# A change to a kernel

A Trainium2 kernel in Tile for eight cores. Each change is traced through the code before it is run; then its result is given, and at the end why.

## The inputs

From the reference program:

~~~python
kernel_name = 'mk_flamingo_gated_d1_seqx_r4_d8b72b'
~~~

The reference program's inputs, by name, type and shape, before any split over the cores:

~~~text
x: bfloat16 [8, 512, 256]
ctx_1024: bfloat16 [8, 1024, 256]
g_xattn: bfloat16 [1]
g_ffn: bfloat16 [1]
L0_xattn_cos: bfloat16 [1024, 32]
L0_xattn_sin: bfloat16 [1024, 32]
L0_xattn_ln_lat_g: bfloat16 [256]
L0_xattn_ln_lat_b: bfloat16 [256]
L0_xattn_ln_ctx_g: bfloat16 [256]
L0_xattn_ln_ctx_b: bfloat16 [256]
L0_xattn_Wq: bfloat16 [256, 1024]
L0_xattn_Wkv: bfloat16 [256, 2048]
L0_xattn_Wo: bfloat16 [1024, 256]
L0_xattn_bo: bfloat16 [256]
L0_ffn_router_w: bfloat16 [64, 256]
L0_ffn_correction_bias: bfloat16 [64]
L0_ffn_up_w: bfloat16 [64, 256, 128]
L0_ffn_down_w: bfloat16 [64, 128, 256]
L0_ffn_shared_up_w: bfloat16 [256, 512]
L0_ffn_shared_down_w: bfloat16 [512, 256]
~~~

## The kernel

This version passes the check below.

~~~python
from contextlib import ExitStack
import concourse.bass as bass
import concourse.tile as tile
from concourse import mybir
from concourse.masks import make_identity
F32 = mybir.dt.float32
BF = mybir.dt.bfloat16
ACT = mybir.ActivationFunctionType
ALU = mybir.AluOpType
AX = mybir.AxisListType
PSUM = bass.MemoryType.PSUM
DRAM = bass.MemoryType.DRAM
CLIP = 11.0
E_LO = 2.789468092868925e-10
EPS = 1e-5
def input_shard_spec():
    b = ("core_a", "core_b", "hbm")
    return {"x": (b, None, None), "ctx_1024": (b, None, None)}
def kernel(tc, ins, outs):
    nc = tc.nc
    V, S, G, T, SY = nc.vector, nc.scalar, nc.gpsimd, nc.tensor, nc.sync
    out = outs[0]
    def after(ins_, dep):
        tc.add_manual_dep(ins_.ins, dep.ins.name,
                          mybir.DependencyInfo(mybir.DependencyClass.Sync, mybir.DependencyReason.DATA),
                          reason="pace the load")
    es = ExitStack()
    con = es.enter_context(tc.tile_pool(name="con", bufs=1))
    pp = es.enter_context(tc.tile_pool(name="pp", bufs=2, space=PSUM))
    dr = es.enter_context(tc.tile_pool(name="dr", bufs=1, space=DRAM))
    eb = ExitStack()
    pb = eb.enter_context(tc.tile_pool(name="pb", bufs=1, side="right"))
    wb = eb.enter_context(tc.tile_pool(name="wb", bufs=2, side="right"))
    ea = ExitStack()
    pa = ea.enter_context(tc.tile_pool(name="pa", bufs=1))
    wa = ea.enter_context(tc.tile_pool(name="wa", bufs=2))
    idf = con.tile([128, 128], F32, name="idf")
    idb = con.tile([128, 128], BF, name="idb")
    make_identity(nc, idf[:])
    G.tensor_copy(idb[:], idf[:])
    mhalf = con.tile([128, 4], F32, name="mhalf")
    V.memset(mhalf[:], -0.5)
    warm = con.tile([128, 2], F32, name="warm")
    S.activation(warm[:], mhalf[:, 0:2], ACT.Exp)
    sgn = con.tile([128, 1], F32, name="sgn")
    for r in range(4):
        V.memset(sgn[r * 32:(r + 1) * 32, :], -1.0 if r % 2 == 0 else 1.0)
    ctx = pa.tile([128, 8, 256], BF, name="ctx")
    x = pa.tile([128, 4, 256], BF, name="x")
    wkv = pa.tile([128, 2, 2048], BF, name="wkv")
    wq = pa.tile([128, 2, 1024], BF, name="wq")
    wo = con.tile([128, 8, 256], BF, name="wo")
    cs = pa.tile([128, 2, 8, 32], BF, name="cs")
    lnp = pa.tile([128, 4, 2], BF, name="lnp")
    gts = con.tile([128, 2], BF, name="gts")
    bo = pa.tile([128, 256], BF, name="bo")
    rw = con.tile([64, 256], BF, name="rw")
    cbias = con.tile([128, 64], BF, name="cbias")
    upw = con.tile([128, 64, 2, 128], BF, name="upw")
    dnw = con.tile([128, 64, 256], BF, name="dnw")
    suw = con.tile([128, 2, 512], BF, name="suw")
    sdw = con.tile([128, 4, 256], BF, name="sdw")
    cin = ins["ctx_1024"][0, :, :].rearrange("(p i) d -> p i d", i=8)
    for c in range(4):
        SY.dma_start(out=ctx[:, 2 * c:2 * c + 2, :], in_=cin[:, 2 * c:2 * c + 2, :])
    S.dma_start(out=cs[:, 0], in_=ins["L0_xattn_cos"][:, :].rearrange("(p i) d -> p i d", i=8))
    S.dma_start(out=cs[:, 1], in_=ins["L0_xattn_sin"][:, :].rearrange("(p i) d -> p i d", i=8))
    S.dma_start(out=x[:], in_=ins["x"][0, :, :].rearrange("(p i) d -> p i d", i=4))
    for j, nm in enumerate(("ln_ctx_g", "ln_ctx_b", "ln_lat_g", "ln_lat_b")):
        G.dma_start(out=lnp[:, j, :], in_=ins["L0_xattn_" + nm][:].rearrange("(p h) -> p h", h=2))
    wkvv = ins["L0_xattn_Wkv"][:, :].rearrange("(p h) c -> p h c", h=2)
    wqv = ins["L0_xattn_Wq"][:, :].rearrange("(p h) c -> p h c", h=2)
    SY.dma_start(out=wkv[:, :, 0:512], in_=wkvv[:, :, 0:512])
    SY.dma_start(out=wq[:, :, 0:512], in_=wqv[:, :, 0:512])
    SY.dma_start(out=wkv[:, :, 1024:1536], in_=wkvv[:, :, 1024:1536])
    SY.dma_start(out=wkv[:, :, 512:1024], in_=wkvv[:, :, 512:1024])
    SY.dma_start(out=wkv[:, :, 1536:2048], in_=wkvv[:, :, 1536:2048])
    SY.dma_start(out=wq[:, :, 512:1024], in_=wqv[:, :, 512:1024])
    SY.dma_start(out=gts[:, 0:1], in_=ins["g_xattn"][None, :].to_broadcast([128, 1]))
    SY.dma_start(out=gts[:, 1:2], in_=ins["g_ffn"][None, :].to_broadcast([128, 1]))
    SY.dma_start(out=bo[:], in_=ins["L0_xattn_bo"][None, :].to_broadcast([128, 256]))
    def late_loads():
        SY.dma_start(out=cbias[:], in_=ins["L0_ffn_correction_bias"][None, :].to_broadcast([128, 64]))
        SY.dma_start(out=rw[:], in_=ins["L0_ffn_router_w"][:, :])
        SY.dma_start(out=wo[:], in_=ins["L0_xattn_Wo"][:, :].rearrange("(k p) c -> p k c", p=128))
        SY.dma_start(out=suw[:], in_=ins["L0_ffn_shared_up_w"][:, :].rearrange("(p h) c -> p h c", h=2))
        SY.dma_start(out=sdw[:], in_=ins["L0_ffn_shared_down_w"][:, :].rearrange("(k p) c -> p k c", p=128))
    def load_experts(c, dep):
        e0 = c * 8
        a = G.dma_start(out=upw[:, e0:e0 + 8],
                        in_=ins["L0_ffn_up_w"][e0:e0 + 8].rearrange("e (p h) c -> p e h c", h=2))
        b = G.dma_start(out=dnw[:, e0:e0 + 8], in_=ins["L0_ffn_down_w"][e0:e0 + 8].rearrange("e p c -> p e c"))
        after(a, dep)
        after(b, dep)
    def ln_stats(pool, src, tiles, nm):
        n = len(tiles)
        st = pool.tile([128, n, 6], F32, name=nm + "st")
        mv = pool.tile([128, n, 2], F32, name=nm + "mv")
        for k, i in enumerate(tiles):
            V.bn_stats(st[:, k, :], src[:, i, :])
        for k in range(n):
            V.bn_aggr(mv[:, k, :], st[:, k, :])
        return mv
    ln32 = pa.tile([128, 4, 2], F32, name="ln32")
    chat = pa.tile([128, 8, 256], BF, name="chat")
    ctxT = pa.tile([128, 2, 1024], BF, name="ctxT")
    latT = pa.tile([128, 2, 512], BF, name="latT")
    cs4 = pa.tile([128, 2, 8, 4, 32], BF, name="cs4")
    for c in range(2):
        for r in range(4):
            S.copy(cs4[:, c, :, r, :], cs[:, c])
    csT = pa.tile([128, 2, 1024], BF, name="csT")
    def cs_half(c, half):
        pt = pp.tile([128, 512], BF, name="pt", tag="gen")
        for i in range(4):
            T.transpose(pt[:, i * 128:(i + 1) * 128], cs4[:, c, half * 4 + i].rearrange("p r d -> p (r d)"), idb[:])
        dst = csT[:, c, half * 512:(half + 1) * 512]
        if c == 0:
            S.copy(dst, pt[:])
        else:
            S.activation(dst, pt[:], ACT.Identity, scale=sgn[:, 0:1])
    for q in range(4):
        tl = (2 * q, 2 * q + 1)
        mv = ln_stats(pa, ctx, tl, f"c{q}")
        ve = pa.tile([128, 2], F32, name=f"cve{q}")
        V.tensor_scalar(ve[:], mv[:, :, 1], EPS, None, ALU.add)
        rs = pa.tile([128, 2], F32, name=f"crs{q}")
        G.tensor_tensor(rs[:], ve[:], mhalf[:, 0:2], ALU.pow)
        if q == 0:
            V.tensor_copy(ln32[:], lnp[:])
        for k, i in enumerate(tl):
            V.tensor_scalar(chat[:, i, :], ctx[:, i, :], mv[:, k, 0:1], rs[:, k:k + 1], ALU.subtract, ALU.mult)
        pt = pp.tile([128, 2, 256], BF, name="pt", tag="gen")
        for h in range(2):
            for k, i in enumerate(tl):
                T.transpose(pt[:, h, k * 128:(k + 1) * 128], chat[:, i, h::2], idb[:])
            S.activation(ctxT[:, h, q * 256:(q + 1) * 256], pt[:, h, :], ACT.Identity,
                         bias=ln32[:, 1, h:h + 1], scale=ln32[:, 0, h:h + 1])
    mv = ln_stats(pa, x, range(4), "x")
    ve = pa.tile([128, 4], F32, name="xve")
    V.tensor_scalar(ve[:], mv[:, :, 1], 1.0 + EPS, EPS * EPS, ALU.mult, ALU.add)
    rs = pa.tile([128, 4], F32, name="xrs")
    G.tensor_tensor(rs[:], ve[:], mhalf[:], ALU.pow)
    xhat = pa.tile([128, 4, 256], BF, name="xhat")
    for i in range(4):
        V.tensor_scalar(xhat[:, i, :], x[:, i, :], mv[:, i, 0:1], rs[:, i:i + 1], ALU.subtract, ALU.mult)
    def lat_half(h):
        pt = pp.tile([128, 512], BF, name="pt", tag="gen")
        for i in range(4):
            T.transpose(pt[:, i * 128:(i + 1) * 128], xhat[:, i, h::2], idb[:])
        S.activation(latT[:, h, :], pt[:], ACT.Identity, bias=ln32[:, 3, h:h + 1], scale=ln32[:, 2, h:h + 1])
    th = con.tile([128, 2], F32, name="th")
    vv = pb.tile([128, 8, 16, 65], BF, name="vv")
    G.memset(vv[:, :, :, 64:65], 1.0)
    kT = pb.tile([128, 8, 1024], BF, name="kT")
    qT = pb.tile([128, 8, 512], BF, name="qT")
    attnT = [con.tile([128, 8, 256], BF, name=f"attnT{i}") for i in range(2)]
    from concourse.mybir import EngineType as ET
    es.enter_context(tc.manual_schedule(engines={ET.PE, ET.Activation, ET.DVE}))
    rot = [0]
    def ptile(nm):
        rot[0] += 1
        if rot[0] % 3 == 0:
            return pp.tile([128, 512], F32, name=nm, tag="y", bufs=1)
        return pp.tile([128, 512], F32, name=nm, tag="gen")
    def vpiece(c, st):
        pv = ptile("pv")
        for h in range(2):
            T.matmul(pv[:], ctxT[:, h, st * 128:(st + 1) * 128], wkv[:, h, 1024 + c * 512:1024 + (c + 1) * 512],
                     start=(h == 0), stop=(h == 1))
        dst = vv[:, st, c * 8:(c + 1) * 8, 0:64]
        s_ = pv[:].rearrange("p (a b) -> p a b", b=64)
        if st % 2 == 0:
            S.copy(dst, s_)
        else:
            V.tensor_copy(dst, s_)
    krs = {}
    def kpiece(p, c):
        if c == 0:
            krs[p] = wa.tile([128, 1024], BF, name="kr")
        kr = krs[p]
        pk = ptile("pk")
        for h in range(2):
            T.matmul(pk[:], wkv[:, h, p * 128:(p + 1) * 128], ctxT[:, h, c * 512:(c + 1) * 512],
                     start=(h == 0), stop=(h == 1))
        S.copy(kr[:, c * 512:(c + 1) * 512], pk[:])
        if c == 1:
            ks = wa.tile([128, 1024], BF, name="ks")
            krs[p] = (kr, ks)
            for b in range(4):
                o = b ^ 1
                SY.dma_start(out=ks[b * 32:(b + 1) * 32, :], in_=kr[o * 32:(o + 1) * 32, :])
    def qpiece(p, hf):
        pq = ptile("pq") if hf == 0 else pp.tile([128, 512], F32, name="pq", tag="gen")
        n0 = hf * 256
        for h in range(2):
            T.matmul(pq[:, 0:256], wq[:, h, p * 128:(p + 1) * 128], latT[:, h, n0:n0 + 256], start=(h == 0), stop=(h == 1))
        V.tensor_copy(qT[:, p, n0:n0 + 256], pq[:, 0:256])
    def rope1(p):
        t1 = wa.tile([128, 1024], BF, name="t1")
        V.tensor_tensor(t1[:], krs[p][0][:], csT[:, 0, :], ALU.mult)
        krs[p] = (t1, krs[p][1])
    def rope2(p):
        t1, ks = krs[p]
        t2 = wa.tile([128, 1024], BF, name="t2")
        dep = V.tensor_tensor(t2[:], ks[:], csT[:, 1, :], ALU.mult)
        load_experts(p, dep)
        V.tensor_tensor(kT[:, p, :], t1[:], t2[:], ALU.add)
    sc_, pe_, pc_, av_, at_ = {}, {}, {}, {}, {}
    def dec(g):
        return g // 32, (g // 4) % 8, g % 4
    def qk(g):
        hf, p, u = dec(g)
        sc = pp.tile([128, 2, 2, 256], F32, name="sc", tag="sc")
        for s2 in range(2):
            st = 2 * u + s2
            for hh in range(2):
                a = hh * 64
                T.matmul(sc[:, hh, s2, :], kT[a:a + 64, p, st * 128:(st + 1) * 128],
                         qT[a:a + 64, p, hf * 256:hf * 256 + 256], start=True, stop=True)
        pe = wb.tile([128, 2, 2, 256], BF, name="pe", bufs=3)
        S.activation(pe[:], sc[:], ACT.Exp, bias=-CLIP, scale=0.125)
        pe_[g] = pe
    def clip(g):
        pc = wb.tile([128, 2, 2, 256], BF, name="pc", bufs=4)
        V.tensor_scalar(pc[:], pe_.pop(g)[:], 1.0, E_LO, ALU.min, ALU.max)
        pc_[g] = pc
    def avm(g):
        hf, p, u = dec(g)
        if u == 0:
            av_[0] = pp.tile([128, 2, 2, 65], F32, name="av", tag="av", bufs=1)
        av, pc = av_[0], pc_.pop(g)
        for s2 in range(2):
            for hh in range(2):
                for nt in range(2):
                    T.matmul(av[:, hh, nt, :], pc[:, hh, s2, nt * 128:(nt + 1) * 128],
                             vv[:, 2 * u + s2, 2 * p + hh, :], start=(u + s2 + hh + nt == 0),
                             stop=(u == 3 and s2 == 1), skip_group_check=True)
        if u == 3:
            rc = wb.tile([128, 2, 2, 1], F32, name="rc")
            V.reciprocal(rc[:], av[:, :, :, 64:65])
            attn = wb.tile([128, 2, 2, 64], BF, name="attn")
            V.tensor_tensor(attn[:].rearrange("p n h d -> p h n d"), av[:, :, :, 0:64],
                            rc[:].to_broadcast([128, 2, 2, 64]), ALU.mult)
            at_[g] = attn
    def fin(g):
        hf, p, u = dec(g)
        attn = at_.pop(g)
        pt = pp.tile([128, 256], BF, name="pta", tag="gen")
        for nt in range(2):
            T.transpose(pt[:, nt * 128:(nt + 1) * 128], attn[:, nt].rearrange("p h d -> p (h d)"), idb[:])
        V.tensor_copy(attnT[hf][:, p, :], pt[:])
    kpiece(0, 0)
    kpiece(0, 1)
    kpiece(1, 0)
    kpiece(1, 1)
    for c in range(2):
        for half in range(2):
            cs_half(c, half)
    rope1(0)
    lat_half(0)
    lat_half(1)
    vpiece(0, 0)
    vpiece(0, 1)
    qpiece(0, 0)
    vpiece(0, 2)
    rope2(0)
    vpiece(0, 3)
    late_loads()
    S.activation(th[:], gts[:], ACT.Tanh)
    xb = con.tile([128, 4, 256], F32, name="xb")
    def make_xb():
        tbo = pa.tile([128, 256], F32, name="tbo")
        V.tensor_scalar(tbo[:], bo[:], th[:, 0:1], None, ALU.mult)
        V.tensor_tensor(xb[:], x[:], tbo[:].unsqueeze(1).to_broadcast([128, 4, 256]), ALU.add)
    fills = {}
    def put(slot, *fs):
        fills.setdefault(slot, []).extend(fs)
    put(0, lambda: vpiece(0, 4), lambda: rope1(1), lambda: vpiece(0, 5))
    put(1, lambda: vpiece(0, 6), lambda: qpiece(1, 0), lambda: rope2(1))
    put(2, lambda: vpiece(0, 7))
    for p in range(2, 8):
        s0 = 4 * (p - 2) + (1 if p == 2 else 0)
        put(s0, lambda p=p: kpiece(p, 0))
        put(s0 + 1, lambda p=p: kpiece(p, 1))
        put(s0 + 2, lambda p=p: qpiece(p, 0), lambda p=p: rope1(p))
        put(4 * p - 2, lambda p=p: rope2(p))
    for i, s0 in enumerate((3, 7, 7, 11, 11, 15, 15, 19)):
        put(s0, lambda i=i: vpiece(1, i))
    for p in range(8):
        put(25 + p, lambda p=p: qpiece(p, 1))
    put(27, make_xb)
    x1 = con.tile([128, 4, 256], F32, name="x1")
    rT = con.tile([128, 2, 64], F32, name="rT")
    xTb = [con.tile([128, 2, 256], BF, name=f"xTb{i}") for i in range(2)]
    cBs = {}
    def trans(hf, pool, pf):
        if hf == 0:
            rwf = pf.tile([64, 256], F32, name="rwf")
            V.tensor_copy(rwf[:], rw[:])
            pt = pp.tile([128, 2, 64], F32, name="ptr", tag="gen")
            for h in range(2):
                T.transpose(pt[:, h, :], rwf[:, h::2], idf[0:64, 0:64])
            V.tensor_copy(rT[:], pt[:])
        mv1 = pf.tile([128, 2, 2], F32, name=f"mv1{hf}")
        st1 = pf.tile([128, 2, 6], F32, name=f"st1{hf}")
        vt = pf.tile([128, 2], F32, name=f"vt{hf}")
        frs = pf.tile([128, 2], F32, name=f"frs{hf}")
        po = [None, None]
        def wo_(nt):
            po[nt] = pp.tile([128, 256], F32, name="po", tag="gen")
            for k in range(8):
                T.matmul(po[nt][:], attnT[hf][:, k, nt * 128:(nt + 1) * 128], wo[:, k, :], start=(k == 0), stop=(k == 7))
        def x1_(nt):
            V.scalar_tensor_tensor(x1[:, 2 * hf + nt, :], po[nt][:], th[:, 0:1], xb[:, 2 * hf + nt, :], ALU.mult, ALU.add)
        def bn_(nt):
            V.bn_stats(st1[:, nt, :], x1[:, 2 * hf + nt, :])
        wo_(0)
        yield
        x1_(0)
        wo_(1)
        yield
        bn_(0)
        x1_(1)
        yield
        V.bn_aggr(mv1[:, 0, :], st1[:, 0, :])
        bn_(1)
        V.bn_aggr(mv1[:, 1, :], st1[:, 1, :])
        V.tensor_scalar(vt[:], mv1[:, :, 1], EPS, None, ALU.add)
        G.tensor_tensor(frs[:], vt[:], mhalf[:, 0:2], ALU.pow)
        yield
        xn = pf.tile([128, 2, 256], F32, name="xn", tag="xn")
        for i in range(2):
            V.tensor_scalar(xn[:, i, :], x1[:, 2 * hf + i, :], mv1[:, i, 0:1], frs[:, i:i + 1],
                            ALU.subtract, ALU.mult)
        yield
        xTf = pf.tile([128, 2, 256], F32, name="xTf", tag="xTf")
        pt = pp.tile([128, 2, 256], F32, name="ptf", tag="gen")
        for h in range(2):
            for i in range(2):
                T.transpose(pt[:, h, i * 128:(i + 1) * 128], xn[:, i, h::2], idf[:])
        yield
        S.copy(xTf[:], pt[:])
        V.tensor_copy(xTb[hf][:], pt[:])
        yield
        plg = pp.tile([128, 2, 64], F32, name="plg", tag="gen")
        for i in range(2):
            for h in range(2):
                T.matmul(plg[:, i, :], xTf[:, h, i * 128:(i + 1) * 128], rT[:, h, :], start=(h == 0), stop=(h == 1))
        tl = lambda n, *sh, dt=F32: pf.tile([128, *sh], dt, name=n, tag="r_" + n)
        sco = tl("sco", 2, 64)
        S.activation(sco[:], plg[:], ACT.Exp, scale=-1.0)
        yield
        sfc = tl("sfc", 2, 64)
        V.tensor_scalar(sco[:], sco[:], 1.0, None, ALU.add)
        V.reciprocal(sco[:, 0, :], sco[:, 0, :])
        yield
        V.reciprocal(sco[:, 1, :], sco[:, 1, :])
        V.tensor_tensor(sfc[:], sco[:], cbias[:].unsqueeze(1).to_broadcast([128, 2, 64]), ALU.add)
        yield
        a = sfc[:].rearrange("p i (g e) -> p (i g) e", e=8)
        t8 = tl("t8", 16, 8)
        for k in range(16):
            V.max(t8[:, k, :], a[:, k, :])
            if k % 6 == 5:
                yield
        gs = tl("gs", 2, 8)
        V.tensor_tensor(gs[:].rearrange("p i g -> p (i g)"), t8[:, :, 0], t8[:, :, 1], ALU.add)
        g8 = tl("g8", 2, 8)
        yield
        for i in range(2):
            V.max(g8[:, i, :], gs[:, i, :])
        gm = tl("gm", 2, 8)
        V.tensor_tensor(gm[:], gs[:], g8[:, :, 3:4].to_broadcast([128, 2, 8]), ALU.is_ge)
        yield
        msk = tl("msk", 2, 64)
        V.tensor_tensor(msk[:].rearrange("p i (g e) -> p (i g) e", e=8), a,
                        gm[:].rearrange("p i g -> p (i g)").unsqueeze(2).to_broadcast([128, 16, 8]), ALU.mult)
        m8, rp = tl("m8", 2, 8), tl("rep", 2, 64)
        for i in range(2):
            V.max(m8[:, i, :], msk[:, i, :])
        yield
        for i in range(2):
            V.match_replace(rp[:, i, :], m8[:, i, :], msk[:, i, :], -1e30)
        w = tl("w", 2, 64)
        V.tensor_tensor(w[:], rp[:], msk[:], ALU.is_lt)
        yield
        V.tensor_tensor(w[:], w[:], sco[:], ALU.mult)
        ws = tl("ws", 2)
        V.tensor_reduce(ws[:], w[:], AX.X, ALU.add)
        yield
        V.tensor_scalar(ws[:], ws[:], 1e-20, 0.4, ALU.add, ALU.mult)
        wr = tl("wr", 2, 1)
        V.reciprocal(wr[:, :, 0], ws[:])
        cmb = tl("cmb", 2, 64, dt=BF)
        V.tensor_tensor(cmb[:], w[:], wr[:].to_broadcast([128, 2, 64]), ALU.mult)
        yield
        pc = pp.tile([64, 256], BF, name="pcT", tag="gen")
        for i in range(2):
            T.transpose(pc[:, i * 128:(i + 1) * 128], cmb[:, i, :], idb[:])
        yield
        cT = con.tile([64, 256], BF, name=f"cT{hf}")
        V.tensor_copy(cT[:], pc[:])
        cd = dr.tile([64, 256], BF, name=f"cd{hf}")
        SY.dma_start(out=cd[:], in_=cT[:])
        cB = pool.tile([128, 64, 256], BF, name=f"cB{hf}")
        cBs[hf] = cB
        for c in range(8):
            SY.dma_start(out=cB[:, c * 8:(c + 1) * 8, :],
                         in_=cd[c * 8:(c + 1) * 8, :].unsqueeze(0).to_broadcast([128, 8, 256]))
    NE = 68
    class Ffn:
        def __init__(self, hf, work, blocks, tag, ytag, lag):
            self.hf, self.work, self.blocks, self.tag, self.lag = hf, work, blocks, tag, lag
            self.y = pp.tile([128, 2, 256], F32, name=f"y{hf}", tag=ytag, bufs=1)
            self.j = 0
            self.hs = {}
        def up(self, j):
            hf, bl = self.hf, self.blocks[j]
            n = len(bl)
            sc = pp.tile([128, n, 256], F32, name=f"u{hf}", tag=self.tag)
            for k, b in enumerate(bl):
                for h in range(2):
                    wt = suw[:, h, b * 128:(b + 1) * 128] if b < 4 else upw[:, b - 4, h, :]
                    T.matmul(sc[:, k, :], wt, xTb[hf][:, h, :], start=(h == 0), stop=(h == 1))
            r = self.work.tile([128, n, 256], BF, name=f"r{hf}")
            S.activation(r[:], sc[:], ACT.Relu)
            hh = self.work.tile([128, n, 256], BF, name=f"hh{hf}")
            if bl[0] < 4:
                V.tensor_tensor(hh[:], r[:], r[:], ALU.mult)
            else:
                q = self.work.tile([128, n, 256], BF, name=f"q{hf}")
                V.tensor_tensor(q[:], r[:], r[:], ALU.mult)
                V.tensor_tensor(hh[:], q[:], cBs[hf][:, bl[0] - 4:bl[0] - 4 + n, :], ALU.mult)
            self.hs[j] = hh
        def down(self, j):
            hh = self.hs.pop(j)
            for k, b in enumerate(self.blocks[j]):
                wt = sdw[:, b, :] if b < 4 else dnw[:, b - 4, :]
                for i in range(2):
                    T.matmul(self.y[:, i, :], hh[:, k, i * 128:(i + 1) * 128], wt,
                             start=(b == 0 and i == 0), stop=(b == NE - 1), skip_group_check=True)
        def step(self):
            nj = len(self.blocks)
            j = self.j
            if j >= nj + self.lag:
                return False
            if j < nj:
                self.up(j)
            if j >= self.lag:
                self.down(j - self.lag)
            self.j += 1
            return True
        def finish(self):
            while self.step():
                pass
            hf = self.hf
            yo = con.tile([128, 512], BF, name=f"yo{hf}")
            V.scalar_tensor_tensor(yo[:], self.y[:].rearrange("p a b -> p (a b)"), th[:, 1:2],
                                   x1[:, 2 * hf:2 * hf + 2, :].rearrange("p a b -> p (a b)"), ALU.mult, ALU.add)
            return yo
    def emit(hf, yo, ev):
        with tc.collective(replica_groups=[list(range(8))], shared_outs=[ev[:]], sems=1) as cc:
            (recv,) = cc.sems
            inc = cc.remote_dma_broadcast_einops(ev[:], yo[:], remote_sem=recv, repeat="R p f -> S p R f")
            cc.wait_inc(recv, inc, acquire=[ev[:]])
        SY.dma_start(out=out[:, :, :].rearrange("r (p i) d -> p r (i d)", i=4)[:, :, hf * 512:(hf + 1) * 512],
                     in_=ev[:])
    LAG = 2
    st = {}
    seqA = {}
    for s in (45, 49):
        seqA[s] = 1
    for s in range(57, 64):
        seqA[s] = 1
    for g in range(64):
        if g == 34:
            ea.close()
            ef = ExitStack()
            pf = ef.enter_context(tc.tile_pool(name="pf", bufs=1, reuse_waits="tile"))
            wf = ef.enter_context(tc.tile_pool(name="wf", bufs=3, reuse_waits="tile"))
            st["t"] = trans(0, pf, pf)
        qk(g)
        if g >= 1:
            clip(g - 1)
        for f in fills.get(g, ()):
            f()
        if g >= LAG:
            avm(g - LAG)
            if g % 4 == 2 and g > 4:
                fin(g - LAG - 1)
        if g >= 35 and st["t"]:
            next(st["t"], None)
        for _ in range(seqA.get(g, 0)):
            if "f" not in st:
                st["f"] = Ffn(0, wf, [[2 * j, 2 * j + 1] for j in range(34)], "gen", "y", 2)
            st["f"].step()
    fA = st["f"]
    clip(63)
    avm(62)
    fA.step()
    avm(63)
    fA.step()
    fin(63)
    eb.close()
    eg = ExitStack()
    pg = eg.enter_context(tc.tile_pool(name="pg", bufs=1, side="right", reuse_waits="tile"))
    wg = eg.enter_context(tc.tile_pool(name="wg", bufs=3, side="right", reuse_waits="tile"))
    for _ in trans(1, pg, pf):
        fA.step()
    yoA = fA.finish()
    evA = pg.tile([128, 8, 512], BF, name="evA", tag="ev")
    emit(0, yoA, evA)
    bl = [list(range(4 * j, 4 * j + 4)) for j in range(16)] + [[64, 65], [66], [67]]
    fB = Ffn(1, wg, bl, "sc", "av", 2)
    yoB = fB.finish()
    evB = pg.tile([128, 8, 512], BF, name="evB", tag="ev")
    emit(1, yoB, evB)
    eg.close()
    ef.close()
    es.close()
~~~

## The check

Each version is built for the chip and then run in the instruction-level simulator with its race detector on. The run must end, and the outputs must be finite and agree with the reference within bounds. A version can fail by a data race, a semaphore race, a deadlock, NaN or inf, wrong values, a read of memory that it has not written, or a refusal by the build. The simulator fills memory that was never written with NaN and refuses most reads of bytes that still belong to an earlier tile. Tile gives a tile its slot at its first write; tiles of one tag take their slots in the order in which the code first writes them, while other ready work may be reordered; a deadlock over slots is found when the kernel is built.

## Change 1, to the kernel above

~~~diff
--- before.py
+++ after.py
@@ -42,6 +42,9 @@
     V.memset(mhalf[:], -0.5)
     warm = con.tile([128, 2], F32, name="warm")
     S.activation(warm[:], mhalf[:, 0:2], ACT.Exp)
+    kT = pb.tile([128, 8, 1024], BF, name="kT")
+    zw = kT[:, 0, 0:512]
+    V.memset(zw, 0.0)
     sgn = con.tile([128, 1], F32, name="sgn")
     for r in range(4):
         V.memset(sgn[r * 32:(r + 1) * 32, :], -1.0 if r % 2 == 0 else 1.0)
@@ -92,6 +95,8 @@
         b = G.dma_start(out=dnw[:, e0:e0 + 8], in_=ins["L0_ffn_down_w"][e0:e0 + 8].rearrange("e p c -> p e c"))
         after(a, dep)
         after(b, dep)
+    from concourse.mybir import EngineType as ET
+    es.enter_context(tc.manual_schedule(engines={ET.PE, ET.Activation, ET.DVE}))
     def ln_stats(pool, src, tiles, nm):
         n = len(tiles)
         st = pool.tile([128, n, 6], F32, name=nm + "st")
@@ -116,34 +121,43 @@
             T.transpose(pt[:, i * 128:(i + 1) * 128], cs4[:, c, half * 4 + i].rearrange("p r d -> p (r d)"), idb[:])
         dst = csT[:, c, half * 512:(half + 1) * 512]
         if c == 0:
-            S.copy(dst, pt[:])
+            V.tensor_copy(dst, pt[:])
         else:
             S.activation(dst, pt[:], ACT.Identity, scale=sgn[:, 0:1])
-    for q in range(4):
-        tl = (2 * q, 2 * q + 1)
-        mv = ln_stats(pa, ctx, tl, f"c{q}")
+    lst = {}
+    def stats(q):
+        mv = ln_stats(pa, ctx, (2 * q, 2 * q + 1), f"c{q}")
         ve = pa.tile([128, 2], F32, name=f"cve{q}")
         V.tensor_scalar(ve[:], mv[:, :, 1], EPS, None, ALU.add)
         rs = pa.tile([128, 2], F32, name=f"crs{q}")
         G.tensor_tensor(rs[:], ve[:], mhalf[:, 0:2], ALU.pow)
-        if q == 0:
-            V.tensor_copy(ln32[:], lnp[:])
-        for k, i in enumerate(tl):
+        lst[q] = (mv, rs)
+    def hat(q):
+        mv, rs = lst[q]
+        for k in range(2):
+            i = 2 * q + k
             V.tensor_scalar(chat[:, i, :], ctx[:, i, :], mv[:, k, 0:1], rs[:, k:k + 1], ALU.subtract, ALU.mult)
+    def ctx_tr(q):
         pt = pp.tile([128, 2, 256], BF, name="pt", tag="gen")
         for h in range(2):
-            for k, i in enumerate(tl):
-                T.transpose(pt[:, h, k * 128:(k + 1) * 128], chat[:, i, h::2], idb[:])
+            for k in range(2):
+                T.transpose(pt[:, h, k * 128:(k + 1) * 128], chat[:, 2 * q + k, h::2], idb[:])
+        for h in range(2):
             S.activation(ctxT[:, h, q * 256:(q + 1) * 256], pt[:, h, :], ACT.Identity,
                          bias=ln32[:, 1, h:h + 1], scale=ln32[:, 0, h:h + 1])
-    mv = ln_stats(pa, x, range(4), "x")
-    ve = pa.tile([128, 4], F32, name="xve")
-    V.tensor_scalar(ve[:], mv[:, :, 1], 1.0 + EPS, EPS * EPS, ALU.mult, ALU.add)
-    rs = pa.tile([128, 4], F32, name="xrs")
-    G.tensor_tensor(rs[:], ve[:], mhalf[:], ALU.pow)
+    xst = {}
+    def x_stats():
+        mv = ln_stats(pa, x, range(4), "x")
+        ve = pa.tile([128, 4], F32, name="xve")
+        V.tensor_scalar(ve[:], mv[:, :, 1], 1.0 + EPS, EPS * EPS, ALU.mult, ALU.add)
+        rs = pa.tile([128, 4], F32, name="xrs")
+        G.tensor_tensor(rs[:], ve[:], mhalf[:], ALU.pow)
+        xst[0] = (mv, rs)
     xhat = pa.tile([128, 4, 256], BF, name="xhat")
-    for i in range(4):
-        V.tensor_scalar(xhat[:, i, :], x[:, i, :], mv[:, i, 0:1], rs[:, i:i + 1], ALU.subtract, ALU.mult)
+    def x_hat():
+        mv, rs = xst[0]
+        for i in range(4):
+            V.tensor_scalar(xhat[:, i, :], x[:, i, :], mv[:, i, 0:1], rs[:, i:i + 1], ALU.subtract, ALU.mult)
     def lat_half(h):
         pt = pp.tile([128, 512], BF, name="pt", tag="gen")
         for i in range(4):
@@ -152,11 +166,8 @@
     th = con.tile([128, 2], F32, name="th")
     vv = pb.tile([128, 8, 16, 65], BF, name="vv")
     G.memset(vv[:, :, :, 64:65], 1.0)
-    kT = pb.tile([128, 8, 1024], BF, name="kT")
     qT = pb.tile([128, 8, 512], BF, name="qT")
     attnT = [con.tile([128, 8, 256], BF, name=f"attnT{i}") for i in range(2)]
-    from concourse.mybir import EngineType as ET
-    es.enter_context(tc.manual_schedule(engines={ET.PE, ET.Activation, ET.DVE}))
     rot = [0]
     def ptile(nm):
         rot[0] += 1
@@ -189,7 +200,7 @@
             krs[p] = (kr, ks)
             for b in range(4):
                 o = b ^ 1
-                SY.dma_start(out=ks[b * 32:(b + 1) * 32, :], in_=kr[o * 32:(o + 1) * 32, :])
+                (SY if b % 2 == 0 else G).dma_start(out=ks[b * 32:(b + 1) * 32, :], in_=kr[o * 32:(o + 1) * 32, :])
     def qpiece(p, hf):
         pq = ptile("pq") if hf == 0 else pp.tile([128, 512], F32, name="pq", tag="gen")
         n0 = hf * 256
@@ -250,14 +261,34 @@
         for nt in range(2):
             T.transpose(pt[:, nt * 128:(nt + 1) * 128], attn[:, nt].rearrange("p h d -> p (h d)"), idb[:])
         V.tensor_copy(attnT[hf][:, p, :], pt[:])
+    pz = pp.tile([128, 512], F32, name="pz", tag="y", bufs=1)
+    for i in range(9):
+        T.matmul(pz[:], zw[:, 0:128], zw, start=True, stop=True)
+    S.copy(ln32[:, 0:2], lnp[:, 0:2])
+    stats(0)
+    stats(1)
+    hat(0)
+    ctx_tr(0)
+    stats(2)
+    hat(1)
+    ctx_tr(1)
     kpiece(0, 0)
+    stats(3)
+    hat(2)
+    ctx_tr(2)
+    hat(3)
+    ctx_tr(3)
     kpiece(0, 1)
+    x_stats()
+    S.copy(ln32[:, 2:4], lnp[:, 2:4])
+    cs_half(0, 0)
+    cs_half(0, 1)
     kpiece(1, 0)
+    cs_half(1, 0)
+    cs_half(1, 1)
     kpiece(1, 1)
-    for c in range(2):
-        for half in range(2):
-            cs_half(c, half)
     rope1(0)
+    x_hat()
     lat_half(0)
     lat_half(1)
     vpiece(0, 0)
@@ -409,33 +440,35 @@
             SY.dma_start(out=cB[:, c * 8:(c + 1) * 8, :],
                          in_=cd[c * 8:(c + 1) * 8, :].unsqueeze(0).to_broadcast([128, 8, 256]))
     NE = 68
+    pools = {}
     class Ffn:
-        def __init__(self, hf, work, blocks, tag, ytag, lag):
-            self.hf, self.work, self.blocks, self.tag, self.lag = hf, work, blocks, tag, lag
+        def __init__(self, hf, steps, ytag, lag):
+            self.hf, self.blocks, self.lag = hf, steps, lag
             self.y = pp.tile([128, 2, 256], F32, name=f"y{hf}", tag=ytag, bufs=1)
             self.j = 0
             self.hs = {}
         def up(self, j):
-            hf, bl = self.hf, self.blocks[j]
+            hf, (bl, tag, pool) = self.hf, self.blocks[j]
+            work = pools[pool]
             n = len(bl)
-            sc = pp.tile([128, n, 256], F32, name=f"u{hf}", tag=self.tag)
+            sc = pp.tile([128, n, 256], F32, name=f"u{hf}", tag=tag)
             for k, b in enumerate(bl):
                 for h in range(2):
                     wt = suw[:, h, b * 128:(b + 1) * 128] if b < 4 else upw[:, b - 4, h, :]
                     T.matmul(sc[:, k, :], wt, xTb[hf][:, h, :], start=(h == 0), stop=(h == 1))
-            r = self.work.tile([128, n, 256], BF, name=f"r{hf}")
+            r = work.tile([128, n, 256], BF, name="r")
             S.activation(r[:], sc[:], ACT.Relu)
-            hh = self.work.tile([128, n, 256], BF, name=f"hh{hf}")
+            hh = work.tile([128, n, 256], BF, name="hh")
             if bl[0] < 4:
                 V.tensor_tensor(hh[:], r[:], r[:], ALU.mult)
             else:
-                q = self.work.tile([128, n, 256], BF, name=f"q{hf}")
+                q = work.tile([128, n, 256], BF, name="q")
                 V.tensor_tensor(q[:], r[:], r[:], ALU.mult)
                 V.tensor_tensor(hh[:], q[:], cBs[hf][:, bl[0] - 4:bl[0] - 4 + n, :], ALU.mult)
             self.hs[j] = hh
         def down(self, j):
             hh = self.hs.pop(j)
-            for k, b in enumerate(self.blocks[j]):
+            for k, b in enumerate(self.blocks[j][0]):
                 wt = sdw[:, b, :] if b < 4 else dnw[:, b - 4, :]
                 for i in range(2):
                     T.matmul(self.y[:, i, :], hh[:, k, i * 128:(i + 1) * 128], wt,
@@ -479,6 +512,7 @@
             ef = ExitStack()
             pf = ef.enter_context(tc.tile_pool(name="pf", bufs=1, reuse_waits="tile"))
             wf = ef.enter_context(tc.tile_pool(name="wf", bufs=3, reuse_waits="tile"))
+            pools["f"] = wf
             st["t"] = trans(0, pf, pf)
         qk(g)
         if g >= 1:
@@ -493,12 +527,12 @@
             next(st["t"], None)
         for _ in range(seqA.get(g, 0)):
             if "f" not in st:
-                st["f"] = Ffn(0, wf, [[2 * j, 2 * j + 1] for j in range(34)], "gen", "y", 2)
+                st["f"] = Ffn(0, [([2 * j, 2 * j + 1], "gen", "f") for j in range(10)]
+                              + [(list(range(b, min(b + 4, NE))), "sc", "g") for b in range(20, NE, 4)], "y", 2)
             st["f"].step()
     fA = st["f"]
     clip(63)
     avm(62)
-    fA.step()
     avm(63)
     fA.step()
     fin(63)
@@ -506,13 +540,15 @@
     eg = ExitStack()
     pg = eg.enter_context(tc.tile_pool(name="pg", bufs=1, side="right", reuse_waits="tile"))
     wg = eg.enter_context(tc.tile_pool(name="wg", bufs=3, side="right", reuse_waits="tile"))
-    for _ in trans(1, pg, pf):
-        fA.step()
+    pools["g"] = wg
+    for k, _ in enumerate(trans(1, pg, pf)):
+        if k % 2 == 0:
+            fA.step()
     yoA = fA.finish()
     evA = pg.tile([128, 8, 512], BF, name="evA", tag="ev")
     emit(0, yoA, evA)
     bl = [list(range(4 * j, 4 * j + 4)) for j in range(16)] + [[64, 65], [66], [67]]
-    fB = Ffn(1, wg, bl, "sc", "av", 2)
+    fB = Ffn(1, [(b, "sc", "g") for b in bl], "av", 2)
     yoB = fB.finish()
     evB = pg.tile([128, 8, 512], BF, name="evB", tag="ev")
     emit(1, yoB, evB)
~~~

### Trace

1. The diff in order:
   - `kT` is allocated earlier, and `zw = kT[:, 0, 0:512]` is zeroed on VectorE.
   - `manual_schedule` is entered before the layer norm code.
   - `cs_half` with c == 0 evacuates on VectorE.
   - The ctx and x norms become `stats`, `hat`, `ctx_tr`, `x_stats` and `x_hat`.
   - Odd `ks` blocks are loaded from the GPSIMD queue.
   - Nine matmuls go into `pz` (tag "y"), and the opening sequence is reordered, with `ln32` written in two halves by ScalarE.
   - `Ffn` takes a list of (blocks, tag, pool). fA has 10 pair steps on "gen"/wf, then quad steps on "sc"/wg.
   - One `fA.step()` goes away, and trans(1) steps fA on even k only.

2. Warm-up operands. Does anything read `zw` unwritten? `V.memset(zw, 0.0)` fills [128, 512] bf16 before `T.matmul(pz[:], zw[:,0:128], zw, ...)`. The stationary operand is 128x128 and the moving one 128x512. The output is 512 fp32, one 2 KiB bank, which is what the Trainium skill allows one matmul. Indexing an AP again is done elsewhere (`a[:, k, :]`).
   - All nine have `start=True`, so each overwrites.
   - `rope2(0)` later writes all of `kT[:, 0, :]` after these reads. That is a write-after-read hazard on one tracked tile, and `qk` reads only after that write. The zeros never reach a score.

3. Does `pz` block tag "y"? It has bufs=1, and its accessors are only the nine matmuls, traced before every `ptile`. kpiece(0,0) is rot 1 (gen), kpiece(0,1) rot 2 (gen) and kpiece(1,0) rot 3 (y). The third waits for the PE to finish `pz`, which is earlier on the same queue. The relative order of ptile calls is unchanged, so later "y" users keep their places. Banks: gen 2, y 1, sc 2x2, av 1, total 8, as before.

4. Layer norm order, now fixed on VectorE, ScalarE and PE. Trace: stats(0), stats(1), hat(0), ctx_tr(0), stats(2), hat(1), ctx_tr(1), kpiece(0,0), stats(3), hat(2), ctx_tr(2), hat(3), ctx_tr(3), kpiece(0,1).
   - hat(0) needs `rs` from the GPSIMD pow, which needs `ve` from stats(0), earlier on VectorE. No backward wait.
   - kpiece(0,0) reads ctxT columns 0:512, filled by q = 0 and 1. kpiece(0,1) reads 512:1024, filled by q = 2 and 3. Both are written by then.
   - `lst[q]` holds tiles with distinct names (c0st, cve0, crs0 and so on), so no slot is shared.

5. `ln32`: who writes each part before it is read? `S.copy(ln32[:, 0:2], lnp[:, 0:2])` precedes ctx_tr, which uses rows 0 and 1. `S.copy(ln32[:, 2:4], ...)` precedes lat_half, which uses rows 2 and 3. The writer is now ScalarE and the reader a ScalarE scale/bias pointer. The Trainium skill warns that same-engine program order alone does not make such a read safe. These are tracked tiles with a read-after-write dependency, and Tile generates the semaphores for such dependencies, so the read waits. The index split covers all four rows.

6. `cs_half`: a bf16 PSUM read by `V.tensor_copy` into SBUF bf16 is legal. cs4 is written by eight ScalarE copies traced before. csT[:, 0] is complete after cs_half(0,0) and (0,1), and rope1(0) comes later. csT[:, 1] is complete before rope2(0). Each `pt` in "gen" is read out inside its own call, so the gen rotation never needs a later instruction.

7. x path: `x_stats()` comes after kpiece(0,1), and `x_hat()` before lat_half(0). `make_xb` reads only `x`. No leftover use of the removed `mv` and `rs` names is visible.

8. The `ks` DMAs on GPSIMD. Could that queue lock? load_experts(p) on GPSIMD waits for the t2 multiply of rope2(p), which needs ks(p), half of it loaded from GPSIMD. Those loads are traced in kpiece(p,1), before load_experts(p). First trip: ks(0) and ks(1) are issued before rope2(0). Middle trip, p = 2: kpiece(2,1) is at slot 2, rope2(2) at slot 6. kpiece(3,1) at slot 5 precedes rope2(2), whose expert load waits only on earlier work. Last trip, p = 7: kpiece at slots 20 and 21, rope2 at 26. Every wait points backwards in trace order. GPSIMD is not fixed by hand, so its emitted order must respect the same dependencies. The copies are bf16 to bf16 within SBUF, legal from this queue, and the sources and destinations are disjoint 32-partition blocks.

9. fA step counts. seqA gives 45, 49 and 57..63, nine steps, j = 0..8. One more before `eb.close()` gives j = 9, the last of `range(10)` with pool "f". `pools["f"]` is set at g == 34. j = 10 first occurs in the trans(1) loop, after `pools["g"] = wg`. A KeyError would need an eleventh step earlier, and there is none.

10. trans(1) yields: ten through the reciprocals, two in the t8 loop (k = 5, 11), then seven more, 19 in all. Even k gives 10 steps, j = 10..19. finish() runs j = 20 and 21 with up, then 22 and 23 with down only. The blocks are 10 + 12 = 22; the quads start at 20, 24, ..., 64, and the last is [64..67], so `stop` at b == 67 is met. The cB slice for that quad is 60:64, inside 64. The expert index reaches 63.

11. Tiles in flight: up(j) leaves hh for j-2, j-1 and j live, then down(j-2) frees one. That is three, matching bufs=3 in wf and wg. At the crossing, down(8) and down(9) read wf tiles while up(10) and up(11) write wg. fB starts after fA.finish has popped every hs, so sharing "hh" in wg needs no later release. A quad in "sc" takes 4 KiB, the two banks that tag already has. Its last earlier users, the scores, are all read by the exp of g = 63. wg tiles are 2 KiB, three tags by three, 18 KiB, as before.

12. Early use of wg: most of its memory belonged to pb and wb. All their accessors (avm(63), fin(63)) are traced before the pool opens, so the slot waits point backwards. cBs[0] is needed first at j = 2, slot 57. trans(0) is stepped from 35 to 53 for its 19 yields, and at 54 it runs to its end, so it is set. cBs[1] is set before fB.

13. Weighing. No fault was found. The riskiest new access is the wg tiles written by fA during trans(1), closed by `pools["g"] = wg` after `eb.close()` together with the step count of ten. Next is the ScalarE-written `ln32` pointer, closed by the tile dependency. The forecast is that the version passes, with the remaining doubt on how the build orders GPSIMD DMAs.

Verdict before the run: it passes the check (chance of passing: 85 in 100).

### Result

The version passed the check.

## Why change 1 passed

A near version read memory that it had not written, or went out of bounds:

~~~text
concourse.bass_interp.WorkerFailure: Worker process crashed during simulation: 1 (exit code 1), 2 (exit code 1), 3 (exit code 1), 4 (exit code 1), 5 (exit code 1), 6 (exit code 1), 7 (exit code 1), 8 (exit code 1)
Worker 1 raised ValueError: kr_249: access pattern [[65536, 2], [1, 32768]] at element offset 32768, with 2-byte elements, spans bytes [0, 65536) of each partition, counted from the tensor's first byte there, but the tensor's bytes there are [0, 2048). On trn2 a run past the end does not wrap into the next partition: it lands on whatever is allocated after the tensor in the same one. Keep the access inside the tensor, or allocate one tensor that covers the whole range
[cut]
~~~

From that version to this one:

~~~diff
--- before.py
+++ after.py
@@ -199,7 +199,7 @@
             ks = wa.tile([128, 1024], BF, name="ks")
             krs[p] = (kr, ks)
-            kv_, sv_ = (t[:].rearrange("(a h d) c -> h a d c", a=2, h=2) for t in (kr, ks))
-            for h in range(2):
-                SY.dma_start(out=sv_[h], in_=kv_[1 - h])
+            for b in range(4):
+                o = b ^ 1
+                (SY if b % 2 == 0 else G).dma_start(out=ks[b * 32:(b + 1) * 32, :], in_=kr[o * 32:(o + 1) * 32, :])
     def qpiece(p, hf):
         pq = ptile("pq") if hf == 0 else pp.tile([128, 512], F32, name="pq", tag="gen")
~~~

The place that could most easily have broken is the half-swap copy into `ks`. The passing line moves one block at a time: `ks[b * 32:(b + 1) * 32, :]` from `kr[o * 32:(o + 1) * 32, :]` with `o = b ^ 1`. Dim 0 is 32 consecutive partitions and dim 1 is 1024 bf16 elements, 2048 bytes, exactly one row of `kr`.

The near version viewed both tiles as `"(a h d) c -> h a d c"`. For `h = 0` its source is `kv_[1]`, starting at element 32 * 1024 = 32768. The `a` dim steps 64 rows, 65536 elements, with count 2; `d` and `c` together are a run of 32 * 1024 = 32768 elements. That is the message's `[[65536, 2], [1, 32768]]` at offset 32768. Only dim 0 selects partitions, so the run covers 65536 bytes of a partition where `kr` has 2048.

The rule is stated by the message, and the Trainium skill's DMA page agrees: a non-leading dim that steps whole partitions stays inside that partition's row. On a chip the page expects mis-addressing rather than a refusal; the near version was not run there.

Issuing half of the copies from GPSIMD changes the queue and not the pattern. Each such load is traced in `kpiece(p, 1)`, ahead of the `load_experts(p, dep)` that depends on it.

The trace in hindsight. The forecast was right. No step's conclusion is false, but two details are wrong. In step 4, `lst[q]` holds only `mv` and `rs` (`c0mv` and `crs0` for q = 0), not `c0st` or `cve0`; all these names are still distinct. In step 7, `make_xb` reads `bo` and `th` as well as `x`, and the change moves neither of them. Step 8 bears most on the outcome: it saw "disjoint 32-partition blocks" and that the waits on GPSIMD point backwards, but it did not test the 2048-byte row bound which the near version broke. Step 13 named the wg tiles as riskiest; the counts behind that hold on recount: nine steps in the loop and one after it, 19 yields, 10 even k, 22 blocks. The doubt about the order of the GPSIMD DMAs is settled for the simulator by the pass. Step 8's words that the emitted order "must respect the same dependencies" rest on Tile's dependency tracking rather than on a printed schedule.

To carry over. When a DMA swaps partition blocks of an SBUF tile, check that partitions are selected by dim 0 alone and that every later dim stays inside one row of the tile.
